# A change to a kernel

A Trainium2 kernel in Tile for eight cores. Each change is traced through the code before it is run; then its result is given, and at the end why.

## The inputs

From the reference program:

~~~python
kernel_name = 'mk_prb_d1_jaxref_r4_4d471f'
_drawn_inputs = setup_float32
def setup_float32(seed: int=0):
    np.random.seed(seed)
    _w = jnp.asarray
    def _L0_attn_setup():
        import jax, jax.numpy as jnp
        import numpy as np
        B, T, D, N, R = (2, 512, 256, 16, 64)
        key = jax.random.key(0)
        ks = jax.random.split(key, 8)
        sc = 0.02
        return {'x': jax.random.normal(ks[0], (B, T, D), jnp.float32), 'W_in': jax.random.normal(ks[1], (2 * D, D), jnp.float32) * sc, 'conv_w': jax.random.normal(ks[2], (D, 3), jnp.float32) * sc, 'W_x': jax.random.normal(ks[3], (R + 2 * N, D), jnp.float32) * sc, 'W_dt': jax.random.normal(ks[4], (D, R), jnp.float32) * sc, 'b_dt': jnp.ones((D,), jnp.float32), 'A_log': jnp.full((D, N), -2.0, jnp.float32), 'D_param': jnp.ones((D,), jnp.float32), 'W_C': jax.random.normal(ks[5], (D, N), jnp.float32) * sc, 'W_out': jax.random.normal(ks[6], (D, D), jnp.float32) * sc}
    _L0_attn_in = _L0_attn_setup()
    def _L0_ffn_setup():
        import jax, jax.numpy as jnp
        import numpy as np
        B, C, D = (2, 512, 256)
        I = 512
        E, K = (8, 2)
        CF = 1.25
        key = jax.random.key(0)
        k1, k2, k3, k4 = jax.random.split(key, 4)
        scale = 0.02
        return {'hidden_states': jax.random.normal(k1, (B, C, D), jnp.float32), 'Wg': jax.random.normal(k2, (E, D), jnp.float32) * scale, 'W1': jax.random.normal(k3, (E, D, 2 * I), jnp.float32) * scale, 'W2': jax.random.normal(k4, (E, I, D), jnp.float32) * scale}
    _L0_ffn_in = _L0_ffn_setup()
    _d = {'L0_attn_x': _L0_attn_in['x'], 'L0_attn_W_in': _L0_attn_in['W_in'], 'L0_attn_conv_w': _L0_attn_in['conv_w'], 'L0_attn_W_x': _L0_attn_in['W_x'], 'L0_attn_W_dt': _L0_attn_in['W_dt'], 'L0_attn_b_dt': _L0_attn_in['b_dt'], 'L0_attn_A_log': _L0_attn_in['A_log'], 'L0_attn_D_param': _L0_attn_in['D_param'], 'L0_attn_W_C': _L0_attn_in['W_C'], 'L0_attn_W_out': _L0_attn_in['W_out'], 'L0_ffn_Wg': _L0_ffn_in['Wg'], 'L0_ffn_W1': _L0_ffn_in['W1'], 'L0_ffn_W2': _L0_ffn_in['W2']}
    _x0 = _d['L0_attn_x']
    _d['L0_attn_x'] = jax.random.normal(jax.random.fold_in(jax.random.key(0), 1), (1, 4096, 256), dtype=_x0.dtype)
    del _x0
    return _d
def setup_float32(seed=0):
    import zlib
    import numpy as np
    out = dict(_drawn_inputs(seed))
    spreads = {'L0_attn_b_dt': (1.0, 0.6), 'L0_attn_A_log': (-2.0, 0.6), 'L0_attn_D_param': (1.0, 0.6)}
    factors = {'L0_attn_W_in': 8.0,
     'L0_attn_conv_w': 8.0,
     'L0_attn_W_x': 8.0,
     'L0_attn_W_C': 8.0,
     'L0_attn_W_out': 8.0,
     'L0_ffn_Wg': 29.056,
     'L0_ffn_W1': 25.376,
     'L0_ffn_W2': 25.32}
    for name, (base, spread) in spreads.items():
        noise = np.random.default_rng([zlib.crc32(name.encode()), seed]).standard_normal(out[name].shape)
        drawn = base * np.exp(spread * noise) if base else spread * noise
        out[name] = jnp.asarray(drawn.astype(out[name].dtype))
    for name, factor in factors.items():
        out[name] = (out[name] * factor).astype(out[name].dtype)
    return out
def setup_inputs():
    return {k: jnp.asarray(v).astype(jnp.bfloat16) for k, v in setup_float32(0).items()}
~~~

## The kernel

This version passes the check below.

~~~python
import math
from contextlib import ExitStack
import numpy as np
import ml_dtypes
import concourse.bass as bass
import concourse.tile as tile
from concourse import mybir
from concourse.expressions import smax, smin
AF = mybir.ActivationFunctionType
ALU = mybir.AluOpType
AX = mybir.AxisListType
BF = mybir.dt.bfloat16
I32 = mybir.dt.int32
F16 = mybir.dt.float16
U32 = mybir.dt.uint32
F32 = mybir.dt.float32
G8 = [list(range(8))]
T, D, E, CAP = 4096, 256, 8, 1280
NK = 4
CHK = T // NK
LN_EPS = 1e-5
DT_EPS = 1e-5
NCH = 5
def input_shard_spec():
    return {}
def _tables(nc):
    bf = ml_dtypes.bfloat16
    ident = np.eye(128, dtype=np.float32)
    upper = np.triu(np.ones((128, 128), np.float32), 1)
    sel = np.zeros((128, 2, 32), np.float32)
    for p in range(128):
        for h in range(2):
            sel[p, h, h * 16 + p // 8] = 1.0
    ramp = np.tile(np.arange(128, dtype=np.float32), (128, 1))
    cst = np.concatenate([ident, upper, sel.reshape(128, 64), ramp], axis=1)
    percore = np.zeros((8, 8, 2), np.float32)
    for c in range(8):
        for p in range(8):
            side, k = divmod(p, 4)
            gone = (side == 0 and k == 0 and c == 0) or (side == 1 and k == 3 and c == 7)
            percore[c, p, 0] = 0.0 if gone else 1.0
            percore[c, p, 1] = 1.0 if p < c else 0.0
    own = np.zeros((8, 128, NK), np.float32)
    for c in range(8):
        for k in range(NK):
            own[c, :, k] = c * 512 + k * 128 + np.arange(128) - 2048
    return (nc.inline_tensor(cst.astype(bf), name="cst_tab"),
            nc.inline_tensor(own, name="own_tab"),
            nc.inline_tensor(percore, name="percore_tab"))
def kernel(tc, ins, outs):
    nc = tc.nc
    out = outs[0]
    x = ins["L0_attn_x"]
    cst_d, own_d, pc_d = _tables(nc)
    V, S, PE, PL = nc.vector, nc.scalar, nc.tensor, nc.gpsimd
    groups = [(0, 1), (1, 4)]
    du_d = [nc.dram_tensor(f"du_d{i}", [16, 4, b - a, 8, 128], BF) for i, (a, b) in enumerate(groups)]
    x_d = nc.dram_tensor("x_d", [8, NK, 128, D], BF)
    y_d = nc.dram_tensor("y_d", [NCH, 8, 2, 128, D], BF)
    b_d = [nc.dram_tensor(f"b_d{i}", [16, b - a, 8, 128], BF) for i, (a, b) in enumerate(groups)]
    pid = nc.sync.partition_id()
    with ExitStack() as st:
        st.enter_context(tc.manual_schedule())
        cp = st.enter_context(tc.tile_pool(name="const", bufs=1))
        wk = st.enter_context(tc.tile_pool(name="work", bufs=2))
        ps = st.enter_context(tc.tile_pool(name="ps", bufs=2, space=bass.MemoryType.PSUM))
        ph = st.enter_context(tc.tile_pool(name="ph", bufs=1, space=bass.MemoryType.PSUM))
        pacc = st.enter_context(tc.tile_pool(name="pacc", bufs=1, space=bass.MemoryType.PSUM))
        def pst(shape, dt, name):
            return ps.tile(shape, dt, name=name, tag="ps")
        ab = [0]
        def pht(shape, dt, name):
            ab[0] ^= 1
            return ph.tile(shape, dt, name=name, tag=f"ph{ab[0]}")
        warm = cp.tile([128, 512], BF, name="warm")
        V.memset(warm[:], 0.0)
        S.preload_act_table_set("natural_log_exp_and_others")
        x2 = x[0]
        xt = cp.tile([128, NK, D], BF, name="xt")
        xr = x2.rearrange("(k r) d -> r k d", k=NK)
        nc.sync.dma_start(xt[:], xr[bass.ds(pid * 128, 128)])
        win = cp.tile([128, 4, D], BF, name="win")
        S.dma_start(win[:], ins["L0_attn_W_in"][:, :].rearrange("(a p) d -> p a d", p=128))
        cst = cp.tile([128, 448], BF, name="cst")
        PL.dma_start(cst[:], cst_d[:, :])
        ident = cst[:, 0:128]
        upper = cst[:, 128:256]
        sel = cst[:, 256:320].rearrange("p (h m) -> p h m", h=2)
        ramp = cst[:, 320:448]
        cw = cp.tile([128, 2, 3], BF, name="cw")
        S.dma_start(cw[:], ins["L0_attn_conv_w"][:, :].rearrange("(a p) d -> p a d", p=128))
        hal = cp.tile([8, D], BF, name="hal")
        pc = cp.tile([8, 2], F32, name="pc")
        nc.sync.dma_start(pc[:], pc_d[bass.ds(pid, 1)].rearrange("o p c -> (o p) c"))
        nc.sync.dma_start(hal[0:1], x2[bass.ds(smax(pid * 128 - 1, 0), 1)])
        nc.sync.dma_start(hal[1:4], x2[bass.ds(pid * 128 + CHK - 1, 2 * CHK + 1)][0:2 * CHK + 1:CHK])
        nc.sync.dma_start(hal[4:7], x2[bass.ds(pid * 128 + 128, 2 * CHK + 1)][0:2 * CHK + 1:CHK])
        nc.sync.dma_start(hal[7:8], x2[bass.ds(smin(pid * 128 + 128 + 3 * CHK, T - 1), 1)])
        own = cp.tile([128, NK], F32, name="own")
        wx = cp.tile([96, D], BF, name="wx")
        S.dma_start(wx[:], ins["L0_attn_W_x"][:, :])
        wg = cp.tile([8, D], BF, name="wg")
        nc.sync.dma_start(wg[:], ins["L0_ffn_Wg"][:, :])
        wdt = cp.tile([128, 2, 64], BF, name="wdt")
        PL.dma_start(wdt[:], ins["L0_attn_W_dt"][:, :].rearrange("(a p) d -> p a d", p=128))
        bdt = cp.tile([1, D], BF, name="bdt")
        PL.dma_start(bdt[:], ins["L0_attn_b_dt"][:][None])
        wc = cp.tile([128, 2, 128], BF, name="wc")
        PL.memset(wc[:], 0.0)
        PL.dma_start(wc[:, :, 96:112], ins["L0_attn_W_C"][:, :].rearrange("(a p) d -> p a d", p=128))
        alog = cp.tile([128, 2, 2], BF, name="alog")
        for h in range(2):
            for nh in range(2):
                nc.sync.dma_start(alog[:, h, nh:nh + 1],
                                  ins["L0_attn_A_log"][bass.ds(pid * 16 + h * 128, 16), nh * 8:nh * 8 + 8][:, :, None])
        dpr = cp.tile([128, 2], BF, name="dpr")
        PL.dma_start(dpr[:], ins["L0_attn_D_param"][:].rearrange("(a p) -> p a", p=128))
        wout = cp.tile([128, 2, D], BF, name="wout")
        PL.dma_start(wout[:], ins["L0_attn_W_out"][:, :].rearrange("(a p) d -> p a d", p=128))
        nc.sync.dma_start(own[:], own_d[bass.ds(pid, 1)].rearrange("o p c -> (o p) c"))
        w1 = cp.tile([128, 2, 1024], BF, name="w1")
        w2 = cp.tile([128, 4, D], BF, name="w2")
        nc.sync.dma_start(w1[:], ins["L0_ffn_W1"][bass.ds(pid, 1)].rearrange("o (k p) f -> p (o k) f", p=128))
        ones = cp.tile([128, 512], BF, name="ones")
        PL.memset(ones[:], 1.0)
        cbias = cp.tile([128, 1], F32, name="cbias")
        V.memset(cbias[:], LN_EPS)
        mv = cp.tile([128, NK + 1, 2], F32, name="mv")
        V.memset(mv[:, 0], 1.0)
        wxT = cp.tile([128, 2, 112], BF, name="wxT")
        V.memset(wxT[:], 0.0)
        cwf = cp.tile([128, 2, 3], F32, name="cwf")
        V.tensor_copy(cwf[:], cw[:])
        dg = cp.tile([128, 2, 3, 128], BF, name="dg")
        for a in range(2):
            for j in range(3):
                V.tensor_scalar(dg[:, a, j], ident, cwf[:, a, j:j + 1], None, op0=ALU.mult)
        def transposes(src_views):
            pt = pst([128, 8, 128], BF, "pt")
            for q, v in enumerate(src_views):
                PE.transpose(pt[:, q], v, ident)
            return pt
        def spin(n):
            dum = pst([128, 512], F32, "dum")
            for _ in range(n):
                PE.matmul(dum[:], warm[:, 0:128], warm[:], start=True, stop=True)
        spin(8)
        wcT = cp.tile([128, 2, 2, 3, 128], BF, name="wcT")
        pws = []
        for dk in range(2):
            pw = pht([128, 2, 512], F32, "pw")
            for a in range(2):
                PE.matmul(pw[:, a, 0:384], win[:, a, dk * 128:dk * 128 + 128], dg[:, a].rearrange("p j e -> p (j e)"), start=True, stop=True)
            pws.append(pw)
        S.copy(wcT[:, 0].rearrange("p a j e -> p a (j e)"), pws[0][:, :, 0:384])
        wdT = cp.tile([64, 2, 128], BF, name="wdT")
        wgT = cp.tile([128, 2, 8], BF, name="wgT")
        stt = cp.tile([128, NK + 1, 6], F32, name="stt")
        lnv = cp.tile([128, NK + 1], F32, name="lnv")
        rstd = cp.tile([128, NK + 1], F32, name="rstd")
        xn = cp.tile([128, NK, D], BF, name="xn")
        hn = cp.tile([8, D], BF, name="hn")
        xnT = cp.tile([128, 2, NK, 132], BF, name="xnT")
        def stats(k):
            V.bn_stats(stt[:, k + 1], xt[:, k])
            V.bn_aggr(mv[:, k + 1], stt[:, k + 1])
        def norm(k):
            V.tensor_scalar(xn[:, k], xt[:, k], mv[:, k + 1, 0:1], rstd[:, k + 1:k + 2], op0=ALU.subtract, op1=ALU.mult)
        def rs(q0, q1):
            S.activation(lnv[:, q0:q1], mv[:, q0:q1, 1], AF.Ln, bias=cbias[:])
            S.activation(rstd[:, q0:q1], lnv[:, q0:q1], AF.Exp, scale=-0.5)
        xs = cp.tile([128, 2, 512], BF, name="xs")
        xd = cp.tile([112, 512], BF, name="xd")
        du = [cp.tile([128, 4, b - a, 128], BF, name=f"du{i}") for i, (a, b) in enumerate(groups)]
        xT = cp.tile([128, NK, 2, 128], BF, name="xT")
        wzT = cp.tile([128, 2, 2, 128], BF, name="wzT")
        woT = cp.tile([128, 2, 2, 128], BF, name="woT")
        wcpT = cp.tile([128, 2, 128], BF, name="wcpT")
        sz = cp.tile([128, NK, D], BF, name="sz")
        class Coll:
            def __init__(self, stream, outs_, extra=()):
                self.extra, self.m = list(extra), 0
                self.ctx = tc.collective(replica_groups=G8, shared_outs=outs_ + self.extra, sems=2 if extra else 1, stream=stream)
                self.cc = self.ctx.__enter__()
                self.outs, self.n = outs_, 0
            def send(self, o, i, **kw):
                self.n += self.cc.remote_dma_broadcast_einops(o, i, remote_sem=self.cc.sems[0], **kw)
            def send_extra(self, o, i, **kw):
                self.m += self.cc.remote_dma_broadcast_einops(o, i, remote_sem=self.cc.sems[1], **kw)
            def done(self):
                self.cc.wait_inc(self.cc.sems[0], self.n, acquire=self.outs)
                if self.extra:
                    self.cc.wait_inc(self.cc.sems[1], self.m, acquire=self.extra)
                self.ctx.__exit__(None, None, None)
        def conv(g, part=None, pcv=None):
            k0, k1 = groups[g]
            w = (k1 - k0) * 128
            if pcv is None:
                pcv = pht([128, 2, 512], F32, "pcv")
            for a in (range(2) if part is None else (part,)):
                i = 0
                for j in range(3):
                    for dk in range(2):
                        PE.matmul(pcv[:, a, 0:w], wcT[:, dk, a, j], xnT[:, dk, k0:k1, 1 + j:129 + j], start=(i == 0), stop=(i == 5))
                        i += 1
            if part != 0:
                S.activation(xs[:, :, k0 * 128:k1 * 128], pcv[:, :, 0:w], AF.Silu)
            return pcv
        pds = {}
        def xdbl(g):
            k0, k1 = groups[g]
            cs, w = slice(k0 * 128, k1 * 128), (k1 - k0) * 128
            pxd = pst([112, 512], F32, "pxd")
            for a in range(2):
                PE.matmul(pxd[:, 0:w], wxT[:, a], xs[:, a, cs], start=(a == 0), stop=(a == 1))
            V.tensor_copy(xd[:, cs], pxd[:, 0:w])
            pd = pht([128, 2, 512], F32, "pd")
            for a in range(2):
                PE.matmul(pd[:, a, 0:w], bdt[:, a * 128:a * 128 + 128], ones[0:1, 0:w], start=True, stop=False)
                PE.matmul(pd[:, a, 0:w], wdT[:, a], xd[0:64, cs], start=False, stop=True)
            pds[g] = pd
        def dtu(g, part):
            k0, k1 = groups[g]
            cs, w = slice(k0 * 128, k1 * 128), (k1 - k0) * 128
            duf = du[g][:].rearrange("p q k t -> p q (k t)")
            if part == 0:
                pds[g] = (pds[g], wk.tile([128, 2, 384], F32, name="sp", bufs=1))
                S.activation(pds[g][1][:, :, 0:w], pds[g][0][:, :, 0:w], AF.Softplus)
                return
            sp = pds[g][1]
            V.tensor_scalar(duf[:, 0:2], sp[:, :, 0:w], DT_EPS, None, op0=ALU.add)
            V.tensor_tensor(duf[:, 2:4], duf[:, 0:2], xs[:, :, cs], op=ALU.mult)
        def fw(g, cc):
            k0, k1 = groups[g]
            cc.send(b_d[g][:], xd[64:80, k0 * 128:k1 * 128].rearrange("p (k t) -> p k t", k=k1 - k0), repeat="R n k t -> S n k R t")
            cc.send(du_d[g][:], du[g][:], rearrange="R (S a) q k t -> S a q k R t")
            cc.done()
        ld = {}
        def big(name, bufs=2):
            return wk.tile([128, 2, CHK], BF, name=name, bufs=bufs)
        def c_dt(k):
            g = 0 if k < 1 else 1
            kk = k - groups[g][0]
            dtb = big("dtb", 3)
            for nh in range(2):
                nc.sync.dma_start(dtb[:, nh], du_d[g][:, nh, kk].rearrange("a r t -> a (r t)")[:, None].to_broadcast([16, 8, CHK]))
            ld[k] = [dtb]
        def c_ub(k):
            g = 0 if k < 1 else 1
            kk = k - groups[g][0]
            ub, bb = big("ub"), big("bb")
            for nh in range(2):
                nc.sync.dma_start(bb[:, nh], b_d[g][nh * 8:nh * 8 + 8, kk].rearrange("n r t -> n (r t)")[None].to_broadcast([16, 8, CHK]))
                nc.sync.dma_start(ub[:, nh], du_d[g][:, 2 + nh, kk].rearrange("a r t -> a (r t)")[:, None].to_broadcast([16, 8, CHK]))
            ld[k] += [ub, bb]
        def c_load(k):
            c_dt(k)
            c_ub(k)
        stats(0)
        early = pacc.tile([128, 8, 128], BF, name="early", tag="b1")
        for k in range(NK):
            for dk in range(2):
                PE.transpose(early[:, 2 * k + dk], xt[:, k, dk * 128:dk * 128 + 128], ident)
        pw_ = pst([128, 8, 128], BF, "pw_")
        for a in range(2):
            PE.transpose(pw_[:, a, 0:96], wx[:, a * 128:a * 128 + 128], ident[0:96, 0:96])
            PE.transpose(pw_[0:64, 2 + a], wdt[:, a], ident)
        late = pacc.tile([128, 8, 128], BF, name="late", tag="b0")
        for dk in range(2):
            for a in range(2):
                PE.transpose(late[:, 2 * dk + a], win[:, 2 + a, dk * 128:dk * 128 + 128], ident)
                PE.transpose(late[:, 4 + 2 * dk + a], wout[:, a, dk * 128:dk * 128 + 128], ident)
        spin(5)
        stats(1)
        stats(2)
        V.tensor_scalar(hal[:], hal[:], pc[:, 0:1], None, op0=ALU.mult)
        V.bn_stats(stt[0:8, 0], hal[:])
        V.bn_aggr(mv[0:8, 0], stt[0:8, 0])
        rs(0, 2)
        S.copy(wcT[:, 1].rearrange("p a j e -> p a (j e)"), pws[1][:, :, 0:384])
        stats(3)
        rs(2, 5)
        S.copy(wxT[:, :, 0:80], pw_[:, 0:2, 0:80])
        S.copy(wxT[:, :, 96:112], pw_[:, 0:2, 80:96])
        S.copy(wdT[:], pw_[0:64, 2:4])
        S.preload_act_table_set("silu_and_others")
        norm(0)
        V.tensor_scalar(hn[:], hal[:], mv[0:8, 0, 0:1], rstd[0:8, 0:1], op0=ALU.subtract, op1=ALU.mult)
        pxn = pht([128, 8, 128], BF, "pxn")
        for dk in range(2):
            PE.transpose(pxn[:, dk], xn[:, 0, dk * 128:dk * 128 + 128], ident)
            PE.transpose(pxn[:, 2 + dk, 0:8], hn[:, dk * 128:dk * 128 + 128], ident[0:8, 0:8])
        spin(2)
        V.tensor_copy(xnT[:, :, 0, 2:130], pxn[:, 0:2])
        V.tensor_copy(xnT[:, :, :, 1], pxn[:, 2:4, 0:4])
        V.tensor_copy(xnT[:, :, :, 130], pxn[:, 2:4, 4:8])
        cfw = Coll("fw", [du_d[0][:], b_d[0][:]], extra=[x_d[:, 0:2]])
        for k in range(1, NK):
            norm(k)
        cfw.send_extra(x_d[:, 0:2], xn[:, 0:2], repeat="R p k d -> S R k p d")
        V.tensor_copy(wzT[:].rearrange("p a b d -> p (a b) d"), late[:, 0:4])
        V.tensor_copy(woT[:].rearrange("p a b d -> p (a b) d"), late[:, 4:8])
        conv(0)
        pt = transposes([xn[:, k, dk * 128:dk * 128 + 128] for dk in range(2) for k in range(1, NK)])
        spin(2)
        S.preload_act_table_set("softplus")
        xdbl(0)
        V.tensor_copy(xnT[:, :, 1:NK, 2:130], pt[:, 0:6].rearrange("p (a k) t -> p a k t", a=2))
        V.tensor_copy(xT[:].rearrange("p k a t -> p (k a) t"), early[:])
        dtu(0, 0)
        S.preload_act_table_set("silu_and_others")
        dtu(0, 1)
        fw(0, cfw)
        c_load(0)
        nc.sync.dma_start(w2[:], ins["L0_ffn_W2"][bass.ds(pid, 1)].rearrange("o (k p) f -> p (o k) f", p=128))
        pw_ = pst([128, 4, 128], BF, "pw_")
        for a in range(2):
            PE.transpose(pw_[:, a, 0:8], wg[:, a * 128:a * 128 + 128], ident[0:8, 0:8])
            PE.transpose(pw_[:, 2 + a], wc[:, a], ident)
        V.tensor_copy(wgT[:], pw_[:, 0:2, 0:8])
        V.tensor_copy(wcpT[:], pw_[:, 2:4])
        pcv = conv(1, 0)
        lps = pst([128, NK + 1, 8], F32, "lps")
        for k in range(NK):
            for dk in range(2):
                PE.matmul(lps[:, k], xT[:, k, dk], wgT[:, dk], start=(dk == 0), stop=(dk == 1))
        for dk in range(2):
            PE.matmul(lps[:, NK], ones[:, 0:128], wgT[:, dk], start=(dk == 0), stop=(dk == 1))
        conv(1, 1, pcv)
        sw = cp.tile([128, 8], F32, name="sw")
        lg = cp.tile([128, NK, 8], F32, name="lg")
        tmp = cp.tile([128, NK, 8], F32, name="tmp")
        sh = [128, NK, 8]
        V.tensor_copy(sw[:], lps[:, NK])
        V.tensor_tensor(tmp[:], sw[:, None, :].to_broadcast(sh), mv[:, 1:NK + 1, 0:1].to_broadcast(sh), op=ALU.mult)
        V.tensor_tensor(lg[:], lps[:, 0:NK], tmp[:], op=ALU.subtract)
        V.tensor_tensor(lg[:], lg[:], rstd[:, 1:NK + 1, None].to_broadcast(sh), op=ALU.mult)
        top = cp.tile([128, NK, 8], F32, name="top")
        for k in range(NK):
            V.max(top[:, k], lg[:, k])
        wh = cp.tile([128, NK, 8], U32, name="wh")
        for k in range(NK):
            V.max_index(wh[:, k], top[:, k], lg[:, k])
        e2 = cp.tile([128, NK, 2], F32, name="e2")
        V.tensor_copy(e2[:], wh[:, :, 0:2])
        sh4 = [128, NK, 2, 8]
        oh = cp.tile(sh4, F32, name="oh")
        V.tensor_tensor(oh[:], ramp[:, None, None, 0:8].to_broadcast(sh4), e2[:, :, :, None].to_broadcast(sh4), op=ALU.is_equal)
        mask = cp.tile([128, NK, 8], BF, name="mask")
        V.tensor_tensor(mask[:], oh[:, :, 0], oh[:, :, 1], op=ALU.add)
        cps = pst([1, 32], F32, "cps")
        PE.matmul(cps[:], ones[:, 0:1], mask[:].rearrange("p k e -> p (k e)"), start=True, stop=True)
        g2 = cp.tile([128, NK, 2], F32, name="g2")
        V.tensor_tensor(g2[:, :, 1], top[:, :, 1], top[:, :, 0], op=ALU.subtract)
        V.tensor_scalar(g2[:, :, 0], g2[:, :, 1], -1.0, None, op0=ALU.mult)
        S.activation(g2[:], g2[:], AF.Tanh, scale=0.5)
        cnt = cp.tile([1, 32], BF, name="cnt")
        V.tensor_copy(cnt[:], cps[:])
        cnts = cp.tile([8, NK, 8], BF, name="cnts")
        cc = Coll("cnt", [cnts[:]])
        cc.send(cnts[:].rearrange("r k e -> r (k e)"), cnt[:], repeat="R p f -> S (R p) f")
        cc.done()
        cx = Coll("xall", [x_d[:, 2:4]])
        cx.send(x_d[:, 2:4], xn[:, 2:4], repeat="R p k d -> S R k p d")
        cx.done()
        for q in range(2):
            pz = pst([128, 2, 256], F32, "pz") if q else pht([128, 2, 256], F32, "pz")
            for k in range(2):
                for dk in range(2):
                    PE.matmul(pz[:, k], xnT[:, dk, 2 * q + k, 2:130], wzT[:, dk].rearrange("p a e -> p (a e)"), start=(dk == 0), stop=(dk == 1))
            S.activation(sz[:, 2 * q:2 * q + 2], pz[:], AF.Silu)
        S.preload_act_table_set("softplus")
        cfw = Coll("fw", [du_d[1][:], b_d[1][:]])
        xdbl(1)
        dtu(1, 0)
        S.preload_act_table_set("exp_and_others")
        sc = cp.tile([128, 2, 2], F32, name="sc")
        S.activation(sc[:], alog[:], AF.Exp)
        S.mul(sc[:], sc[:], -1.0)
        dpf = cp.tile([128, 2], F32, name="dpf")
        V.tensor_copy(dpf[:], dpr[:])
        cm = cp.tile([128, 2, 512], BF, name="cm")
        dxs = cp.tile([128, 2, 512], BF, name="dxs")
        for a in range(2):
            V.tensor_scalar(dxs[:, a], xs[:, a], dpf[:, a:a + 1], None, op0=ALU.mult)
        acc = cp.tile([8, NK, 8], F32, name="acc")
        preb = cp.tile([8, NK, 8], BF, name="preb")
        acf = cp.tile([8, NK, 8], BF, name="acf")
        acl = cp.tile([8, NK, 8], BF, name="acl")
        gp = {}
        def gate_a():
            V.tensor_scalar(g2[:], g2[:], 0.5, 0.5, op0=ALU.mult, op1=ALU.add)
            V.tensor_scalar(e10[:], e2[:], float(CAP // 128), None, op0=ALU.mult)
            V.tensor_scalar(ecap[:], e2[:], 256.0, None, op0=ALU.mult)
            V.memset(acc[:, 0], 0.0)
            for k in range(1, NK):
                V.tensor_tensor(acc[:, k], acc[:, k - 1], cnts[:, k - 1], op=ALU.add)
            V.tensor_scalar(preb[:], cnts[:], pc[:, 1:2], None, op0=ALU.mult)
            V.tensor_copy(acf[:], acc[:])
            V.tensor_tensor(acl[:], acc[:], acf[:], op=ALU.subtract)
            pps = pst([128, 32], F32, "pps")
            PE.matmul(pps[:], upper, mask[:].rearrange("p k e -> p (k e)"), start=True, stop=False)
            for i, t_ in enumerate((preb, acf, acl)):
                PE.matmul(pps[:], ones[0:8, 0:128], t_[:].rearrange("p k e -> p (k e)"), start=False, stop=(i == 2))
            gp["pps"] = pps
        s8 = [128, NK, 2]
        e10, ecap, pos, lof, col, far, keep, yix = (cp.tile(s8, F32, name=n_) for n_ in ("e10", "ecap", "pos", "lof", "col", "far", "keep", "yix"))
        posi, loi = (cp.tile(s8, I32, name=n_) for n_ in ("posi", "loi"))
        yiu = cp.tile(s8, U32, name="yiu")
        lhot = cp.tile([128, NK, 2, 128], F16, name="lhot")
        rhot = cp.tile([128, NK, 2, 80], F16, name="rhot")
        tab = cp.tile([128, 8, 10], F16, name="tab")
        tabr = cp.tile([128, 8, 10], F16, name="tabr")
        tsum = cp.tile([128, 10], F32, name="tsum")
        xiu = cp.tile([128, 10], U32, name="xiu")
        def gate_b():
            V.tensor_tensor(oh[:], oh[:], gp["pps"][:].rearrange("p (k e) -> p k e", k=NK)[:, :, None].to_broadcast(sh4), op=ALU.mult)
            V.tensor_reduce(pos[:], oh[:], axis=AX.X, op=ALU.add)
            V.tensor_copy(posi[:], pos[:])
            V.tensor_scalar(loi[:], posi[:], 127, None, op0=ALU.bitwise_and)
            V.tensor_copy(lof[:], loi[:])
            V.tensor_tensor(col[:], pos[:], lof[:], op=ALU.subtract)
            V.scalar_tensor_tensor(col[:], col[:], 1.0 / 128, e10[:], op0=ALU.mult, op1=ALU.add)
            V.tensor_scalar(far[:], pos[:], float(CAP), 1000.0, op0=ALU.is_ge, op1=ALU.mult)
            V.tensor_tensor(col[:], col[:], far[:], op=ALU.add)
            tps = pst([128, 80], F32, "tps")
            c8, l8, o8 = [128, NK, 2, 80], [128, NK, 2, 128], [128, NK, 2, 80]
            V.tensor_tensor(rhot[:], ramp[:, None, None, 0:80].to_broadcast(c8), col[:, :, :, None].to_broadcast(c8), op=ALU.is_equal)
            V.tensor_tensor(lhot[:], ramp[:, None, None].to_broadcast(l8), lof[:, :, :, None].to_broadcast(l8), op=ALU.is_equal)
            PL.tensor_tensor(rhot[:], rhot[:], own[:, :, None, None].to_broadcast(c8), op=ALU.mult)
            for k in range(NK):
                for c in range(2):
                    PE.matmul(tps[:], lhot[:, k, c], rhot[:, k, c], start=(k + c == 0), stop=(k == NK - 1 and c == 1))
            S.copy(tab[:].rearrange("p e h -> p (e h)"), tps[:])
        def tab_send():
            ct = Coll("tab", [tabr[:]])
            ct.send(tabr[:], tab[:], rearrange="R p S c -> S p R c")
            ct.done()
        def gate_c():
            V.tensor_reduce(tsum[:], tabr[:].rearrange("p r c -> p c r"), axis=AX.X, op=ALU.add)
            V.tensor_scalar(xiu[:], tsum[:], 2048.0, None, op0=ALU.add)
        def gate_d():
            V.tensor_scalar(keep[:], pos[:], float(CAP), None, op0=ALU.is_lt)
            V.tensor_tensor(g2[:], g2[:], keep[:], op=ALU.mult)
            V.tensor_scalar(loi[:], posi[:], 8, None, op0=ALU.logical_shift_right)
            V.tensor_tensor(yix[:], pos[:], ecap[:], op=ALU.add)
            V.tensor_copy(lof[:], loi[:])
            V.scalar_tensor_tensor(yix[:], lof[:], 7 * 256.0, yix[:], op0=ALU.mult, op1=ALU.add)
            V.tensor_tensor(yiu[:], yix[:], keep[:], op=ALU.mult)
        def gate_e():
            g8 = [128, NK, 2, 128]
            PL.tensor_tensor(gdg[:], ident[:, None, None].to_broadcast(g8), g2[:, :, :, None].to_broadcast(g8), op=ALU.mult)
        gdg = cp.tile([128, NK, 2, 128], BF, name="gdg")
        oacc = [pacc.tile([128, 2, D], F32, name=f"oacc{q}", tag=f"b{q}") for q in range(2)]
        for q in range(2):
            PE.matmul(oacc[q][:], ident, xt[:, 2 * q:2 * q + 2], start=True, stop=False, skip_group_check=True)
        xgs, hins, pjs, hhs = {}, {}, {}, {}
        def m_gather(c):
            xg = wk.tile([128, 2, D], BF, name="xg", bufs=5)
            for i in range(2):
                PL.indirect_dma_start(out=xg[:, i], out_offset=None, in_=x_d[:].rearrange("r k p d -> (r k p) d"),
                                      in_offset=bass.IndirectOffsetOnAxis(ap=xiu[:, 2 * c + i:2 * c + i + 1], axis=0))
            xgs[c] = xg
        def m_tr(c):
            pt = pst([128, 2, 2, 128], BF, "ptr")
            for dk in range(2):
                for i in range(2):
                    PE.transpose(pt[:, dk, i], xgs[c][:, i, dk * 128:dk * 128 + 128], ident)
            xgs[c] = wk.tile([128, 2, 256], BF, name="xgT", bufs=5)
            S.copy(xgs[c][:], pt[:].rearrange("p k i t -> p k (i t)"))
        def m_half(c, o, tag):
            p = ph.tile([128, 4, 256], F32, name="p" + tag, tag=tag)
            for f in range(4):
                for dk in range(2):
                    PE.matmul(p[:, f], w1[:, dk, o + f * 128:o + f * 128 + 128], xgs[c][:, dk], start=(dk == 0), stop=(dk == 1))
            return p
        def m_inp(c):
            hins[c] = wk.tile([128, 4, 256], BF, name="hin", bufs=3)
            S.activation(hins[c][:], m_half(c, 0, "ph0")[:], AF.Gelu)
        def m_gate(c):
            hhs[c] = wk.tile([128, 4, 256], BF, name="hh", bufs=3)
            S.copy(hhs[c][:], m_half(c, 512, "ph1")[:])
        def m_mul(c):
            V.tensor_tensor(hhs[c][:], hhs[c][:], hins.pop(c)[:], op=ALU.mult)
        def m_out(c):
            po = pst([128, 2, D], F32, "pom")
            for i in range(2):
                for f in range(4):
                    PE.matmul(po[:, i], hhs[c][:, f, i * 128:i * 128 + 128], w2[:, f], start=(f == 0), stop=(f == 3))
            yo = wk.tile([128, 2, D], BF, name="yo", bufs=3)
            S.copy(yo[:], po[:])
            if c == 0:
                ycol.append(tc.collective(replica_groups=G8, shared_outs=[y_d[i] for i in range(NCH)], sems=NCH, stream="y"))
                ycol.append(ycol[0].__enter__())
            cy = ycol[1]
            y_inc = cy.remote_dma_broadcast_einops(y_d[c], yo[:], remote_sem=cy.sems[c], repeat="R p i d -> S R i p d")
            if c == NCH - 1:
                for i in range(NCH):
                    cy.wait_inc(cy.sems[i], y_inc, acquire=[y_d[i]])
                ycol[0].__exit__(None, None, None)
        ygs, ycol = {}, []
        def y_gather(k):
            yg = wk.tile([128, 2, D], BF, name="yg", bufs=4)
            for c in range(2):
                PL.indirect_dma_start(out=yg[:, c], out_offset=None, in_=y_d[:].rearrange("c r i p d -> (c r i p) d"),
                                      in_offset=bass.IndirectOffsetOnAxis(ap=yiu[:, k, c:c + 1], axis=0))
            ygs[k] = yg
        def y_comb(k):
            for c in range(2):
                PE.matmul(oacc[k // 2][:, k % 2], gdg[:, k, c], ygs[k][:, c], start=False, stop=False, skip_group_check=True)
        sprev, ats, bxs = {}, {}, {}
        def c_exp(k, i0=0, i1=4):
            for i in range(i0, i1):
                h, nh = divmod(i, 2)
                at = wk.tile([128, CHK], F32, name="at", bufs=10)
                S.activation(at[:], ld[k][0][:, h], AF.Exp, scale=sc[:, h, nh:nh + 1])
                ats[k, i] = at
        def c_bx(n):
            k, i = divmod(n, 4)
            h, nh = divmod(i, 2)
            bx = wk.tile([128, CHK], BF, name="bx", bufs=8)
            (PL if n == 1 or n >= 8 else V).tensor_tensor(bx[:], ld[k][1][:, h], ld[k][2][:, nh], op=ALU.mult)
            bxs[k, i] = bx
        def c_scan(k, i):
            s = wk.tile([128, CHK], BF, name=f"s{i}")
            init = sprev[k - 1, i][:, CHK - 1:CHK] if k else 0.0
            V.tensor_tensor_scan(s[:], ats[k, i][:], bxs[k, i][:], init, op0=ALU.mult, op1=ALU.add)
            sprev[k, i] = s
        srs, pos_ = {}, {}
        sums = {}
        def c_pe(k, i0=0, i1=4):
            if i0 == 0:
                sums[k] = ph.tile([64, 512], F32, name="pss3", tag="ph0") if k == NK - 1 else pst([64, 512], F32, "pss")
            for i in range(i0, i1):
                sv = sprev[k, i][:].rearrange("p (r q t) -> p q r t", r=8, q=2)
                for q in range(2):
                    PE.matmul(sums[k][32 * q:32 * q + 32], sel[:, i // 2], sv[:, q], start=(i == 0), stop=(i == 3), tile_position=(0, 32 * q), skip_group_check=True)
        def c_sum(k):
            ss = wk.tile([64, 8, 64], BF, name="ss")
            S.copy(ss[:].rearrange("p r t -> p (r t)"), sums[k][:])
            sr = cp.tile([128, 4, 64], BF, name=f"sr{k}")
            cb = Coll("bw", [sr[:]])
            cb.send(sr[:], ss[:], rearrange="R (c a) S t -> S (R a) c t", sizes={"c": 4})
            cb.done()
            srs[k] = sr
        def c_fin(k):
            y = wk.tile([128, 2, 128], BF, name="y")
            kt = slice(k * 128, k * 128 + 128)
            V.tensor_tensor(y[:].rearrange("p h (q t) -> p q h t", q=2), srs[k][:].rearrange("p (q h) t -> p q h t", q=2),
                            cm[:, :, kt].rearrange("p h (q t) -> p q h t", q=2), op=ALU.mult)
            V.tensor_tensor(y[:], y[:], dxs[:, :, kt], op=ALU.add)
            pos_[k] = pst([128, 256], F32, "po")
            for a in range(2):
                PE.matmul(pos_[k][:], y[:, a], woT[:, a].rearrange("p a e -> p (a e)"), start=(a == 0), stop=(a == 1))
        def c_res(k):
            res = wk.tile([128, 256], F32, name="res", bufs=4)
            V.tensor_tensor(res[:], pos_.pop(k)[:], sz[:, k], op=ALU.mult)
            return res
        ob = cp.tile([128, NK, D], BF, name="ob")
        class Outs:
            def __init__(self, ks):
                self.ks = ks
                self.og = {k: wk.tile([128, 8, D], BF, name="og") for k in ks}
            def __enter__(self):
                self.ctx = tc.collective(replica_groups=G8, shared_outs=[self.og[k][:] for k in self.ks], sems=len(self.ks), stream="out")
                self.cc = self.ctx.__enter__()
                return self
            def send(self, k):
                V.tensor_tensor(ob[:, k], oacc[k // 2][:, k % 2], rss[k][:], op=ALU.add)
                self.n = self.cc.remote_dma_broadcast_einops(self.og[k][:], ob[:, k], remote_sem=self.cc.sems[self.ks.index(k)], repeat="R p f -> S p R f")
            def __exit__(self, *a):
                for i, k in enumerate(self.ks):
                    self.cc.wait_inc(self.cc.sems[i], self.n, acquire=[self.og[k][:]])
                self.ctx.__exit__(*a)
                for k in self.ks:
                    nc.sync.dma_start(out[0, k * CHK:(k + 1) * CHK].rearrange("(r p) d -> p r d", p=128), self.og[k][:])
        def cmat(a):
            pC = pst([128, 512], F32, "pC")
            PE.matmul(pC[:], wcpT[96:112, a], xd[96:112], start=True, stop=True, tile_position=(96, 0))
            S.copy(cm[:, a], pC[:])
        nb = [0]
        def bx(n=1):
            for _ in range(n):
                if nb[0] < 16:
                    c_bx(nb[0])
                    nb[0] += 1
        def sums_of(k):
            c_pe(k)
            c_sum(k)
        def fin(k):
            c_fin(k)
            rss[k] = c_res(k)
        def m_pair(c):
            m_inp(c)
            m_gate(c)
        def m_pair(c):
            m_inp(c)
            m_gate(c)
        def m_pair(c):
            m_inp(c)
            m_gate(c)
        rss = {}
        c_exp(0)
        gate_a()
        dtu(1, 1)
        bx(2)
        fw(1, cfw)
        gate_b()
        tab_send()
        c_load(1)
        c_dt(2)
        c_exp(1)
        cmat(0)
        cmat(1)
        c_scan(0, 0)
        gate_c()
        for c in range(NCH):
            m_gather(c)
        gate_d()
        gate_e()
        c_scan(0, 1)
        bx(2)
        c_ub(2)
        c_scan(0, 2)
        c_exp(2, 0, 2)
        m_tr(0)
        c_exp(2, 2, 4)
        m_tr(1)
        spin(4)
        c_scan(0, 3)
        m_pair(0)
        m_tr(2)
        sums_of(0)
        m_pair(1)
        m_tr(3)
        m_tr(4)
        bx(4)
        c_load(3)
        bx(3)
        c_scan(1, 0)
        c_scan(1, 1)
        m_mul(0)
        m_out(0)
        m_pair(2)
        bx()
        c_scan(1, 2)
        m_mul(1)
        m_out(1)
        m_pair(3)
        bx()
        c_scan(1, 3)
        m_mul(2)
        m_out(2)
        m_pair(4)
        bx()
        c_scan(2, 0)
        m_mul(3)
        m_out(3)
        bx()
        c_exp(3, 0, 1)
        c_fin(0)
        c_scan(2, 1)
        rss[0] = c_res(0)
        m_mul(4)
        m_out(4)
        bx()
        sums_of(1)
        c_exp(3, 1, 4)
        c_scan(2, 2)
        c_scan(2, 3)
        c_scan(3, 0)
        y_gather(0)
        y_gather(1)
        sums_of(2)
        y_gather(2)
        c_fin(1)
        c_scan(3, 1)
        rss[1] = c_res(1)
        c_fin(2)
        y_comb(0)
        y_comb(1)
        with Outs((0, 1)) as oo:
            oo.send(0)
            oo.send(1)
        rss[2] = c_res(2)
        y_gather(3)
        c_scan(3, 2)
        c_pe(3, 0, 3)
        y_comb(2)
        y_comb(3)
        spin(4)
        c_scan(3, 3)
        c_pe(3, 3, 4)
        c_sum(3)
        with Outs((2, 3)) as oo:
            oo.send(2)
            fin(3)
            oo.send(3)
~~~

## The check

Each version is built for the chip and then run in the instruction-level simulator with its race detector on. The run must end, and the outputs must be finite and agree with the reference within bounds. A version can fail by a data race, a semaphore race, a deadlock, NaN or inf, wrong values, a read of memory that it has not written, or a refusal by the build. The simulator fills memory that was never written with NaN and refuses most reads of bytes that still belong to an earlier tile. Tile gives a tile its slot at its first write; tiles of one tag take their slots in the order in which the code first writes them, while other ready work may be reordered; a deadlock over slots is found when the kernel is built.

## Change 1, to the kernel above

~~~diff
--- before.py
+++ after.py
@@ -548,10 +548,11 @@
             kt = slice(k * 128, k * 128 + 128)
             V.tensor_tensor(y[:].rearrange("p h (q t) -> p q h t", q=2), srs[k][:].rearrange("p (q h) t -> p q h t", q=2),
                             cm[:, :, kt].rearrange("p h (q t) -> p q h t", q=2), op=ALU.mult)
-            V.tensor_tensor(y[:], y[:], dxs[:, :, kt], op=ALU.add)
             pos_[k] = pst([128, 256], F32, "po")
             for a in range(2):
-                PE.matmul(pos_[k][:], y[:, a], woT[:, a].rearrange("p a e -> p (a e)"), start=(a == 0), stop=(a == 1))
+                PE.matmul(pos_[k][:], dxs[:, a, kt], woT[:, a].rearrange("p a e -> p (a e)"), start=(a == 0), stop=False)
+            for a in range(2):
+                PE.matmul(pos_[k][:], y[:, a], woT[:, a].rearrange("p a e -> p (a e)"), start=False, stop=(a == 1))
         def c_res(k):
             res = wk.tile([128, 256], F32, name="res", bufs=4)
             V.tensor_tensor(res[:], pos_.pop(k)[:], sz[:, k], op=ALU.mult)
@@ -560,20 +561,25 @@
         class Outs:
             def __init__(self, ks):
                 self.ks = ks
-                self.og = {k: wk.tile([128, 8, D], BF, name="og") for k in ks}
+                self.og = {k: wk.tile([128, 8, D], BF, name="og", tag=("og", "og", "ub", "bb")[k]) for k in ks}
+            def parts(self, k):
+                return (slice(0, 64), slice(64, 128)) if k == NK - 1 else (slice(0, 128),)
             def __enter__(self):
-                self.ctx = tc.collective(replica_groups=G8, shared_outs=[self.og[k][:] for k in self.ks], sems=len(self.ks), stream="out")
+                self.keys = [(k, i) for k in self.ks for i in range(len(self.parts(k)))]
+                self.ctx = tc.collective(replica_groups=G8, shared_outs=[self.og[k][:] for k in self.ks], sems=len(self.keys), stream="out")
                 self.cc = self.ctx.__enter__()
                 return self
             def send(self, k):
                 V.tensor_tensor(ob[:, k], oacc[k // 2][:, k % 2], rss[k][:], op=ALU.add)
-                self.n = self.cc.remote_dma_broadcast_einops(self.og[k][:], ob[:, k], remote_sem=self.cc.sems[self.ks.index(k)], repeat="R p f -> S p R f")
+                for i, p in enumerate(self.parts(k)):
+                    self.n = self.cc.remote_dma_broadcast_einops(self.og[k][p], ob[p, k], remote_sem=self.cc.sems[self.keys.index((k, i))], repeat="R p f -> S p R f")
             def __exit__(self, *a):
-                for i, k in enumerate(self.ks):
-                    self.cc.wait_inc(self.cc.sems[i], self.n, acquire=[self.og[k][:]])
+                for j, (k, i) in enumerate(self.keys):
+                    self.cc.wait_inc(self.cc.sems[j], self.n, acquire=[self.og[k][self.parts(k)[i]]])
                 self.ctx.__exit__(*a)
-                for k in self.ks:
-                    nc.sync.dma_start(out[0, k * CHK:(k + 1) * CHK].rearrange("(r p) d -> p r d", p=128), self.og[k][:])
+                for k, i in self.keys:
+                    p = self.parts(k)[i]
+                    nc.sync.dma_start(out[0, k * CHK:(k + 1) * CHK].rearrange("(r p) d -> p r d", p=128)[p], self.og[k][p])
         def cmat(a):
             pC = pst([128, 512], F32, "pC")
             PE.matmul(pC[:], wcpT[96:112, a], xd[96:112], start=True, stop=True, tile_position=(96, 0))
@@ -632,8 +638,6 @@
         m_tr(2)
         sums_of(0)
         m_pair(1)
-        m_tr(3)
-        m_tr(4)
         bx(4)
         c_load(3)
         bx(3)
@@ -641,7 +645,9 @@
         c_scan(1, 1)
         m_mul(0)
         m_out(0)
+        m_tr(3)
         m_pair(2)
+        m_tr(4)
         bx()
         c_scan(1, 2)
         m_mul(1)
@@ -679,20 +685,20 @@
         c_fin(2)
         y_comb(0)
         y_comb(1)
-        with Outs((0, 1)) as oo:
+        c_pe(3, 0, 2)
+        with Outs((0, 1, 2)) as oo:
             oo.send(0)
             oo.send(1)
-        rss[2] = c_res(2)
-        y_gather(3)
-        c_scan(3, 2)
-        c_pe(3, 0, 3)
-        y_comb(2)
+            rss[2] = c_res(2)
+            y_gather(3)
+            y_comb(2)
+            c_scan(3, 2)
+            oo.send(2)
+        c_pe(3, 2, 3)
         y_comb(3)
-        spin(4)
         c_scan(3, 3)
         c_pe(3, 3, 4)
         c_sum(3)
-        with Outs((2, 3)) as oo:
-            oo.send(2)
+        with Outs((3,)) as oo:
             fin(3)
             oo.send(3)
~~~

### Trace

1. The hunks in diff order.
- `c_fin`: the DVE add of `dxs` into `y` goes; two matmuls with `dxs[:, a, kt]` as stationary operand open the group in `po` (tag `ps`), and the two `y` matmuls continue it.
- `Outs`: `og` for k=2 moves to tag `ub`, for k=3 to tag `bb`. There is one semaphore per (k, part), and k=3 is split at partition 64 for send, wait and output DMA.
- `m_tr(3)` and `m_tr(4)` move after `m_out(0)`, around `m_pair(2)`.
- Tail: `c_pe(3, ...)` is cut as 0-2, 2-3, 3-4. Block 2 joins the first `Outs`, whose body now holds `c_res(2)`, `y_gather(3)`, `y_comb(2)` and `c_scan(3, 2)`. `spin(4)` goes, and the last `Outs` holds k=3 alone.

2. `c_fin` values. Formerly y = sr*cm + dxs, then the sum over a of y[:, a].T @ woT[:, a]. Now the sum is split by linearity. `dxs` is [128, 2, 512] and the old add used `dxs[:, :, kt]` against `y` [128, 2, 128], so `dxs[:, a, kt]` is the [128, 128] block that went into `y[:, a]`. It is bf16 in SBUF with unit step, a legal stationary operand. `dxs` is written by `V.tensor_scalar(dxs[:, a], xs[:, a], dpf...)` for all 512 columns, before `c_fin(0)`. One bf16 rounding disappears, so the result is no less exact.

3. `c_fin` flags. The matmuls run dxs a=0 (start), dxs a=1, y a=0, y a=1 (stop). All write [128, 256] F32, 1024 bytes in one bank, and no other group shares that `ps` slot. The Trainium skill's PSUM page says only the first matmul of a group should clear the written-bits; here exactly one does. `y` is now written once and read by PE afterwards, a tracked dependency.

4. Do the `ps` slots (two, one bank each) jam now that the dxs matmuls can claim `po` early? Tail order is pss1, pss2, po1, po2, po3. po1 needs pss1 released by `S.copy(ss...)` in `c_sum(1)`; po2 needs pss2 likewise; po3 needs po1 read by `c_res(1)`, earlier on DVE. Each release depends only on earlier instructions. For po0, the preceding tiles are pom2 and pom3, both drained by `S.copy(yo...)`. No cycle.

5. Moved transposes. `ps` order around them is ptr2, pss0, pom0, ptr3, ptr4, pom1. ptr3 takes pss0's slot after its ScalarE copy, ptr4 takes pom0's after the yo copy, and pom1 takes ptr3's after the xgT copy. `m_pair(3)` reads `xgs[3]` after `m_out(1)` and `m_pair(4)` after `m_out(2)`; both `m_tr` calls come earlier. All five gathers were issued before, and `xg` and `xgT` each have five buffers. ScalarE order is yo0, xgT3, gelu2, gate2, xgT4, with nothing waiting on a later entry.

6. Tag `ub` for og2. `big("ub")` is [128, 2, 1024] BF, 4096 bytes per partition; `og` is [128, 8, 256] BF, also 4096. `big` asks for 2 buffers and `og` takes the pool default, 2. First writes in order: ub0, ub1, ub2, ub3, og2. Can peers write og2 while ub2 or ub3 is still read? The readers are `c_bx(n)`. The `bx` calls run 2, 4, 8, 11, 12, 13, 14, 15, 16, the last right after `m_out(4)`. So n=8..11 (ub2) and n=12..15 (ub3) are all issued before `Outs((0, 1, 2))`. The tile is named in `shared_outs` when the collective is entered, and its slot waits for ub2's release. The second `Outs` of the old code relied on that same entry: og2 and og3 reused slots of og0 and og1 while output DMAs read them. og3 in `bb` follows bb2 in the same way, later still.

7. Semaphores. First `Outs`: keys (0,0), (1,0), (2,0), three sems, each send indexed by its key. Second: (3,0), (3,1), two sems. `self.n` holds the last send's count: is it right for every wait? In the first `Outs` all three transfers are 128 x 256; in the second both are 64 x 256, so one count fits all. No two sends share a semaphore, hence no wait can be met by another transfer's increments. A stream with fewer sems the second time already occurs: "fw" has two, then one.

8. Part slices. `og[k][p]` is [64, 8, 256] and `ob[p, k]` is [64, 256], matching "R p f -> S p R f". The partition offset is dim 0, as required. Each half is acquired by its own wait, and the two output DMAs follow both waits and the exit. The output view, rearranged to [128, 8, 256] and sliced by p, has the matching shape, and both halves cover all rows. Every printed call acquires an AP listed in `shared_outs`; here halves of a listed AP are acquired. The lines of the builder that treat this are not printed.

9. `sums[3]` in `ph0`. The last earlier `ph0` user is `m_half(4, 0, "ph0")`, read by Gelu before `c_fin(0)`. `c_pe(3, 0, 2)` reads sprev[3,0] and sprev[3,1], both scanned earlier. i=0 starts in each quadrant 0-31 and 32-63, i=1..2 continue, i=3 stops. Matmuls between them go to other banks (b1, ps), so the bits survive. `c_pe(3, 2, 3)` follows `c_scan(3, 2)`, and `c_pe(3, 3, 4)` follows `c_scan(3, 3)`.

10. `oacc[1]` (bank b1) is now read halfway. PE: `y_comb(2)`; DVE: `send(2)` reads `oacc[1][:, 0]`; PE: `y_comb(3)` writes `oacc[1][:, 1]`. Is this a bank conflict? Same bank, different columns, two engines; the PSUM page warns that disjoint columns still collide. Both are accesses of one tile, and Tile orders same-bank pairs within a tensor, so `y_comb(3)` waits for the DVE add. The same page allows a synchronised read in the middle of a group. k=2's columns are complete by then: x residual plus c=0 and c=1. A DVE read leaves the bits alone, so k=3's columns still accumulate on the identity matmul's data.

11. Cross-engine order in the body. DVE: add0, add1, c_res(2), c_scan(3,2), add2. add2 waits on `y_comb(2)`, which needs ygs[2], gathered before the block, and gdg. c_res(2) reads po2, finished by `c_fin(2)`. PE: y_comb(2), c_pe(3,2,3), y_comb(3), where ygs[3] comes from the fourth yg buffer. c_scan(3,2) needs at and bx tiles already written. The first `Outs` waits come after all three sends on every core, and no send needs a peer's later step. The deleted `spin(4)` wrote only a dummy tile, whose removal takes away just a slot wait.

12. `rss[2]` is set before `send(2)`; `rss[3]` is set by `fin(3)` before `send(3)`. `fin(3)` needs sr3 from `c_sum(3)`, closed before the last `Outs`. `res` has four buffers for four tiles.

13. Weighing. No certain fault appears. The riskiest access is the peers' write into og2 on ub2's bytes, closed by `shared_outs=[self.og[k][:] for k in self.ks]` together with the last `bx()` before `sums_of(1)`. The half-tile acquire leaves some residual doubt. The forecast is that the version passes.

Verdict before the run: it passes the check (chance of passing: 86 in 100).

### Result

The version passed the check.

## Why change 1 passed

A near version deadlocked:

~~~text
concourse.bass_interp.DeadlockException: Deadlock detected!
Tile og_1016 (needed by I-1018, InstRemoteDMABroadcastHostgenTriggerAnt from kernel.py::570) is waiting for a slot of tag 'og' (without tag= or offset=, a tile's tag is its name) of pool 'work' (bufs=2); all of that tag's slots are held by og_1014, og_1015.
If the tiles on a line above must be live at the same time, raise bufs= for their tag or give some of them another tag.
Core 0, ins I-1019, InstRegisterAlu from kernel.py::570 deadlocked waiting for instruction I-1018, InstRemoteDMABroadcastHostgenTriggerAnt from kernel.py::570 to start in instruction I-1019
[cut]
~~~

From that version to this one:

~~~diff
--- before.py
+++ after.py
@@ -562,5 +562,5 @@
             def __init__(self, ks):
                 self.ks = ks
-                self.og = {k: wk.tile([128, 8, D], BF, name="og") for k in ks}
+                self.og = {k: wk.tile([128, 8, D], BF, name="og", tag=("og", "og", "ub", "bb")[k]) for k in ks}
             def parts(self, k):
                 return (slice(0, 64), slice(64, 128)) if k == NK - 1 else (slice(0, 128),)
~~~

The easiest place to break was the first `Outs`, which now holds three receive tiles at once. In the kernel before the change each `Outs` had two, exactly the two slots of tag `og` in the `work` pool. Here `og0` and `og1` are freed only by the output DMAs that `__exit__` issues after `self.ctx.__exit__(*a)`, so a third tile of that tag cannot get a slot while the collective is open.

`tag=("og", "og", "ub", "bb")[k]` keeps this right: `og2` uses a slot of `ub` and `og3` one of `bb`. Tiles of both tags are 4096 bytes per partition. The readers of ub2 and ub3 end with the sixteenth `c_bx`, issued before `sums_of(1)`, so that slot comes free without help from the `Outs` block.

The near version differs in that line alone. Its message says `og_1016`, needed by I-1018, waits for tag `og` while `og_1014` and `og_1015` hold both slots. I-1018 is a remote-DMA trigger from line 570, which by the line numbers of the diff is `self.cc = self.ctx.__enter__()`, so it is made on entering the collective. Deciding rule, from the message and the code: with `bufs=2`, two live tiles of a tag block a third.

The trace in hindsight. The forecast was right. Step 6 decided it, with the correct `bx` count, but no step counted the live `og` tiles: three would have met two slots.

Step 8, "the two output DMAs follow both waits and the exit", holds for the order of the lines only and is false of the run: `wait_inc` executes nothing, and each half's DMA waits for its own half's count. Step 9, "other banks (b1, ps)", is false: between the pieces of `c_pe(3, ...)` only `y_comb(2)` and `y_comb(3)` run matmuls, both in b1. Step 7 rests "one count fits all" on equal sizes; each sender adds 2 whatever the size.

The builder's handling of a half-tile acquire was left open in step 8; the pass settles it for the build and the simulator only. Behaviour on a chip: not run.

To carry over. When a change puts more receive tiles into one collective, count all of them that share a tag against the `bufs` of that tag. For a tile moved to another tag, check that tag's size and that its earlier tiles' last readers do not depend on the collective.
